# A change to a kernel

A Trainium2 kernel in raw Bass. Each change is traced through the code before it is run; then its result is given, and at the end why.

## The inputs

From the reference program:

~~~python
kernel_name = 'mk_conv_seq_d1_conv_nhwc768_a81cee'
_drawn_inputs = setup_inputs
def setup_inputs(seed: int = 0):
    np.random.seed(seed)
    _w = jnp.asarray
    def _rec_inputs():
        import jax
        import jax.numpy as jnp
        _gk = jax.random.key(seed)
        x = -4.65e-05 + 0.9999 * jax.random.normal(jax.random.fold_in(_gk, 1), (4, 128, 128, 768), jnp.float32)
        return x
    x = _rec_inputs()
    def _L0_conv_setup():
        import jax, jax.numpy as jnp
        import numpy as np
        B, H, W, C = (4, 128, 128, 768)
        NUM_BLOCKS = 8
        BLOCK = C // NUM_BLOCKS
        HSF = 1
        SCALE = 0.02
        LAMBD = 0.01
        HARD_FRAC = 1.0
        def softshrink(v, lambd):
            return jnp.where(v > lambd, v - lambd, jnp.where(v < -lambd, v + lambd, 0.0))
        key = jax.random.key(seed)
        ks = jax.random.split(key, 5)
        return {'x': jax.random.normal(ks[0], (B, H, W, C), dtype=jnp.float32), 'w1': SCALE * jax.random.normal(ks[1], (2, NUM_BLOCKS, BLOCK, BLOCK * HSF), dtype=jnp.float32), 'b1': SCALE * jax.random.normal(ks[2], (2, NUM_BLOCKS, BLOCK * HSF), dtype=jnp.float32), 'w2': SCALE * jax.random.normal(ks[3], (2, NUM_BLOCKS, BLOCK * HSF, BLOCK), dtype=jnp.float32), 'b2': SCALE * jax.random.normal(ks[4], (2, NUM_BLOCKS, BLOCK), dtype=jnp.float32)}
    _L0_conv_all = _L0_conv_setup()
    _L0_conv_in = {k: v for k, v in _L0_conv_all.items() if k in ('w1', 'b1', 'w2', 'b2', )}
    del _L0_conv_all
    return {
        "x": x,
        "L0_conv_w1": _L0_conv_in["w1"],
        "L0_conv_b1": _L0_conv_in["b1"],
        "L0_conv_w2": _L0_conv_in["w2"],
        "L0_conv_b2": _L0_conv_in["b2"],
    }
def setup_inputs(seed=0):
    import zlib
    import numpy as np
    out = dict(_drawn_inputs(seed))
    spreads = {}
    factors = {'L0_conv_b1': 8.0}
    for name, (base, spread) in spreads.items():
        noise = np.random.default_rng([zlib.crc32(name.encode()), seed]).standard_normal(out[name].shape)
        drawn = base * np.exp(spread * noise) if base else spread * noise
        out[name] = jnp.asarray(drawn.astype(out[name].dtype))
    for name, factor in factors.items():
        out[name] = (out[name] * factor).astype(out[name].dtype)
    return out
~~~

## The kernel

This version passes the check below.

~~~python
from contextlib import ExitStack
import concourse.bass as bass
from concourse import mybir
ACT = mybir.ActivationFunctionType
ALU = mybir.AluOpType
F32 = mybir.dt.float32
F32R = mybir.dt.float32r
B, H, W, C = 4, 128, 128, 768
NB = 8
CB = C // NB
LAMBD = 0.01
HC = H // 2 + 1
HS = H // 2 - 1
KW = W // 2 + 1
PAIRS = 2
STEPS = B * NB // PAIRS
CG = 4
NG = CB // CG
KU = 3
NU = 1 + (KW - 2) // KU
HG = 5
NF = HC // HG
STORE_AFTER = (3, 6, 9, 12)
LOADS = 4
STORES = 2 * len(STORE_AFTER)
WEIGHT_DMAS = 5
COLS = {}
_at = 0
for _name, _n in (("fwd_w", W), ("fwd_h", 2 * HC), ("inv_h", H), ("inv_w_even", W), ("inv_w_odd", W),
                  ("merge_even", H), ("merge_odd", H)):
    COLS[_name] = (_at, _at + _n)
    _at += _n
TABLE = _at
def transform_table():
    import numpy as np
    def cos(a, b):
        k = np.outer(a, b) % 128
        v = np.cos(2 * np.pi * k / 128)
        v[(k == 32) | (k == 96)] = 0.0
        return v
    def sin(a, b):
        return cos(a, b) * 0 + np.where(np.outer(a, b) % 64 == 0, 0.0, np.sin(2 * np.pi * (np.outer(a, b) % 128) / 128))
    n = np.arange(128)
    kw = np.arange(1, 64)
    kh = np.concatenate([np.arange(0, 65), -np.arange(1, 64)])
    fwd_w = np.zeros((128, 128))
    fwd_w[:, 0] = 1.0
    fwd_w[:, 1] = 1.0 - 2.0 * (n % 2)
    fwd_w[:, 2::2] = cos(n, kw)
    fwd_w[:, 3::2] = -sin(n, kw)
    half = np.arange(0, 65)
    fwd_h = np.concatenate([cos(n, half), sin(n, half)], 1)
    inv_h = np.concatenate([cos(kh, half), sin(kh, kw)], 1)
    inv_even = np.zeros((128, 128))
    inv_even[0] = 1.0
    inv_even[1] = 1.0 - 2.0 * (n % 2)
    inv_even[2::2] = 2.0 * cos(kw, n)
    inv_even[3::2] = -2.0 * sin(kw, n)
    inv_odd = np.zeros((128, 128))
    inv_odd[0] = -1.0
    inv_odd[1] = -(1.0 - 2.0 * (n % 2))
    inv_odd[2::2] = -2.0 * sin(kw, n)
    inv_odd[3::2] = -2.0 * cos(kw, n)
    flip = (kh[:, None] == -kh[None, :]) | ((kh[:, None] + kh[None, :]) == 128)
    eye = np.eye(128)
    merge_even = (eye + flip) / 2
    merge_odd = (eye - flip) / 2
    return np.concatenate([fwd_w / 128, fwd_h, inv_h, inv_even / 128, inv_odd / 128,
                           merge_even, merge_odd], 1).astype(np.float32)
def build(nc, x, w1, b1, w2, b2, table, out):
    with ExitStack() as ctx:
        def sb(name, shape, dt=F32):
            return ctx.enter_context(nc.sbuf_tensor(name, shape, dt))
        def sem(name):
            return ctx.enter_context(nc.semaphore(name))
        tab = sb("tab", [128, TABLE])
        xs = [sb(f"x{p}", [W, H, CB]) for p in range(PAIRS)]
        ydg = sb("ydg", [128, 128, CB])
        w1s = sb("w1s", [CB, 2, CB])
        w1n = sb("w1n", [CB, CB])
        b1s = sb("b1s", [CB, 2])
        w2r = sb("w2r", [CB + 1, 2, CB])
        w2i = sb("w2i", [CB, 2, CB])
        pcopy = [sb(f"pcopy{j}", [CB, KU, 2 * HC]) for j in range(2)]
        z = [sb(f"z{j}", [CB, 2, KU, H]) for j in range(2)]
        hid = [sb(f"hid{j}", [CB + 1, 2, KU, H]) for j in range(2)]
        clamped = [sb(f"clamped{j}", [128, KU, 2 * CB]) for j in range(2)]
        edge = sb("edge", [128, 2, 2, CB])
        vcopy = [sb(f"vcopy{j}", [W, HG, CB]) for j in range(3)]
        ps = ctx.enter_context(nc.psum_tensor("ps", [128, 8, 512], F32))
        table_loaded = sem("table_loaded")
        ones_set = sem("ones_set")
        x_loaded = [sem(f"x_loaded{p}") for p in range(PAIRS)]
        stored = [sem(f"stored{p}") for p in range(PAIRS)]
        weights_loaded = sem("weights_loaded")
        weights_ready = sem("weights_ready")
        line_done = sem("line_done")
        line_act = sem("line_act")
        line_dve = sem("line_dve")
        p_done = sem("p_done")
        q_done = sem("q_done")
        p_copied = sem("p_copied")
        z_ready = sem("z_ready")
        mix1r_done = sem("mix1r_done")
        mix1i_done = sem("mix1i_done")
        hid_ready = sem("hid_ready")
        mix2_done = sem("mix2_done")
        clamp_done = sem("clamp_done")
        shrunk = sem("shrunk")
        merge_done = sem("merge_done")
        merged = sem("merged")
        u_done = sem("u_done")
        v_done = sem("v_done")
        v_copied = sem("v_copied")
        plus_ready = sem("plus_ready")
        minus_ready = sem("minus_ready")
        y_ready = sem("y_ready")
        def mat(name):
            a, b = COLS[name]
            return tab[:, a:b]
        P_BANK, Q_BANK, O_BANK, M_BANK, E_BANK = 0, 1, 2, 4, 7
        def line_bank(stage, g):
            return (g + 2) % 8 if stage == 0 else g % 8
        def line_psum(bank):
            return ps[:, bank, :].rearrange("p (c k) -> p k c", c=CG)
        def odd_rows(g):
            return max(HG * g, 1), min(HG * g + HG, H // 2)
        def mirror(t, a, b):
            return t[:, H - a:H - b:-1, :]
        with nc.Block() as block:
            @block.sync
            def _(sp):
                sp.dma_start(tab[:], table).then_inc(table_loaded, 16)
                def load_x(n, b, p):
                    src = x[bass.ds(b, 1), :, :, bass.ds(n * CB, CB)].rearrange("o h w c -> (o w) h c")
                    for i in range(LOADS):
                        rows = slice(i * H // LOADS, (i + 1) * H // LOADS)
                        sp.dma_start(xs[p][:, rows, :], src[:, rows, :]).then_inc(x_loaded[p], 16)
                def load_weights(n):
                    one = bass.ds(n, 1)
                    sp.dma_start(w1s[:], w1[:, one].rearrange("r o i j -> (o i) r j")).then_inc(weights_loaded, 16)
                    sp.dma_start(b1s[:], b1[:, one].rearrange("r o (i z) -> (o i) r z", z=1)).then_inc(weights_loaded, 16)
                    sp.dma_start(w2r[0:CB], w2[:, one].rearrange("r o i j -> (o i) r j")).then_inc(weights_loaded, 16)
                    sp.dma_start(w2r[CB:CB + 1], b2[:, one].rearrange("r o j -> o r j")).then_inc(weights_loaded, 16)
                    sp.dma_start(w2i[:, 1, :], w2[0:1, one].rearrange("r o i j -> (r o i) j")).then_inc(weights_loaded, 16)
                with nc.allow_non_contiguous_dma(reason="biases, one element per partition"):
                    load_x(0, 0, 0)
                    load_weights(0)
                    load_x(0, 1, 1)
                    def step(t, last):
                        for p in range(PAIRS):
                            q = t * PAIRS + p
                            if p == PAIRS - 1 and not last:
                                sp.wait_ge(mix2_done, NU * q + NU)
                                load_weights((q + 1) // B)
                            b = q % B
                            dst = out[bass.ds(b, 1), :, :, bass.ds(q // B * CB, CB)].rearrange("o h w c -> (o w) h c")
                            a = 0
                            for g in STORE_AFTER:
                                e = HG * (g + 1)
                                sp.wait_ge(y_ready, NF * q + NF + g + 1)
                                sp.dma_start(dst[:, a:e, :], xs[p][:, a:e, :]).then_inc(stored[p], 16)
                                lo, hi = H - min(e, H // 2) + 1, H - max(a, 1) + 1
                                sp.dma_start(dst[:, lo:hi, :], xs[p][:, lo:hi, :]).then_inc(stored[p], 16)
                                a = e
                            sp.wait_ge(stored[p], (t + 1) * 16 * STORES)
                            if not last:
                                load_x((q + PAIRS) // B, (q + PAIRS) % B, p)
                    with sp.Fori(0, STEPS - 1) as t:
                        step(t, False)
                    step(STEPS - 1, True)
            @block.tensor
            def _(pe):
                def lines(q, t, p, stage):
                    src = xs[p] if stage == 0 else ydg
                    rhs = mat("fwd_w") if stage == 0 else mat("inv_h")
                    for g in range(NG):
                        bank = line_bank(stage, g)
                        if g >= 8:
                            freed = line_dve if g % 2 else line_act
                            pe.wait_ge(freed, NG * q + stage * NG // 2 + (g - 8) // 2 + 1)
                        elif stage == 0 and g % 2 == 0:
                            pe.wait_ge(y_ready, NF * q + NF - 4 + g // 2 + 1)
                        for j in range(CG):
                            mm = pe.matmul(ps[:, bank, j * 128:(j + 1) * 128], src[:, :, g * CG + j], rhs,
                                           start=True, stop=True)
                        mm.then_inc(line_done, 1)
                def lines_moved(q, stage):
                    n = NG * q + (stage + 1) * NG // 2
                    pe.wait_ge(line_act, n)
                    pe.wait_ge(line_dve, n)
                def fwd_h(q, v):
                    if v:
                        pe.wait_ge(z_ready, NU * q + v)
                    for part in range(2 if v else 1):
                        for k in range(KU if v else 2):
                            idx = 2 * (1 + KU * (v - 1) + k) + part if v else k
                            mm = pe.matmul(ps[0:CB, part, k * 2 * HC:(k + 1) * 2 * HC], ydg[:, idx, :], mat("fwd_h"),
                                           start=True, stop=True)
                        mm.then_inc((p_done, q_done)[part], 1)
                def mix1(q, v):
                    pe.wait_ge(z_ready, NU * q + v + 1)
                    if v:
                        pe.wait_ge(hid_ready, NU * q + v)
                    n = (KU if v else 2)
                    zr, zi = z[v % 2][:, 0, 0:n, :], z[v % 2][:, 1, 0:n, :]
                    o = [ps[0:CB, O_BANK + i, 0:n * H] for i in range(2)]
                    pe.matmul(o[0], w1s[:, 0, :], zr, start=True, stop=False)
                    pe.matmul(o[0], w1n[:], zi, start=False, stop=True).then_inc(mix1r_done, 1)
                    pe.matmul(o[1], w1s[:, 0, :], zi, start=True, stop=False)
                    pe.matmul(o[1], w1s[:, 1, :], zr, start=False, stop=True).then_inc(mix1i_done, 1)
                def mix2(q, v):
                    pe.wait_ge(hid_ready, NU * q + v + 1)
                    if v:
                        pe.wait_ge(shrunk, NU * q + v)
                    for k in range(KU if v else 2):
                        o = ps[:, M_BANK + k, 0:2 * CB]
                        pe.matmul(o, hid[v % 2][:, 0, k, :], w2r[:].rearrange("p r c -> p (r c)"),
                                  start=True, stop=False)
                        mm = pe.matmul(o, hid[v % 2][0:CB, 1, k, :], w2i[:].rearrange("p r c -> p (r c)"),
                                       start=False, stop=True)
                    mm.then_inc(mix2_done, 1)
                def merge(q):
                    pe.wait_ge(shrunk, NU * q + 1)
                    o = ps[:, E_BANK, 0:2 * CB].rearrange("p (k c) -> p k c", k=2)
                    pe.matmul(o, mat("merge_even"), edge[:, :, 0, :], start=True, stop=False)
                    pe.matmul(o, mat("merge_odd"), edge[:, :, 1, :], start=False, stop=True).then_inc(merge_done, 1)
                def rows(q, g):
                    bank = 2 * (g % 4)
                    if g >= 4:
                        pe.wait_ge(y_ready, NF * q + NF + g - 3)
                    a, b = odd_rows(g)
                    pe.matmul(ps[:, bank + 1, 0:(b - a) * CB], mat("inv_w_odd"),
                              ydg[:, HC + a - 1:HC + b - 1, :].rearrange("p h c -> p (h c)"),
                              start=True, stop=True).then_inc(v_done, 1)
                    pe.matmul(ps[:, bank, 0:HG * CB], mat("inv_w_even"),
                              ydg[:, HG * g:HG * g + HG, :].rearrange("p h c -> p (h c)"),
                              start=True, stop=True).then_inc(u_done, 1)
                pe.wait_ge(table_loaded, 16)
                pe.wait_ge(ones_set, 2)
                with pe.Fori(0, STEPS) as t:
                    for p in range(PAIRS):
                        q = t * PAIRS + p
                        pe.wait_ge(x_loaded[p], (t + 1) * 16 * LOADS)
                        lines(q, t, p, 0)
                        lines_moved(q, 0)
                        if p == 0:
                            pe.wait_ge(weights_ready, t + 1)
                        for v in range(NU + 2):
                            if v < NU:
                                fwd_h(q, v)
                            if 1 <= v <= NU:
                                mix1(q, v - 1)
                            if v >= 2:
                                mix2(q, v - 2)
                            if v == 4:
                                merge(q)
                        pe.wait_ge(shrunk, NU * q + NU)
                        pe.wait_ge(merged, q + 1)
                        lines(q, t, p, 1)
                        lines_moved(q, 1)
                        for g in range(NF):
                            rows(q, g)
            @block.scalar
            def _(act):
                def lines(q, stage):
                    for g in range(0, NG, 2):
                        act.wait_ge(line_done, 2 * NG * q + stage * NG + g + 1)
                        act.copy(ydg[:, :, g * CG:(g + 1) * CG], line_psum(line_bank(stage, g))).then_inc(line_act, 1)
                act.wait_ge(ones_set, 2)
                with act.Fori(0, STEPS) as t:
                    for p in range(PAIRS):
                        q = t * PAIRS + p
                        lines(q, 0)
                        if p == 0:
                            act.wait_ge(weights_loaded, (t + 1) * 16 * WEIGHT_DMAS)
                            act.mul(w1n[:], w1s[:, 1, :], -1.0)
                            act.mul(w2i[:, 0, :], w2r[0:CB, 1, :], -1.0).then_inc(weights_ready, 1)
                        for v in range(NU + 1):
                            if 1 <= v < NU:
                                act.wait_ge(p_done, NU * q + v + 1)
                                if v >= 2:
                                    act.wait_ge(z_ready, NU * q + v - 1)
                                act.copy(pcopy[v % 2][:].rearrange("p k n -> p (k n)"),
                                         ps[0:CB, P_BANK, 0:KU * 2 * HC]).then_inc(p_copied, 1)
                            if v >= 1:
                                u = v - 1
                                n = (KU if u else 2) * H
                                if u >= 2:
                                    act.wait_ge(mix2_done, NU * q + u - 1)
                                for i in range(2):
                                    act.wait_ge((mix1r_done, mix1i_done)[i], NU * q + u + 1)
                                    ins = act.activation(hid[u % 2][0:CB, i].rearrange("p k n -> p (k n)")[:, 0:n],
                                                         ps[0:CB, O_BANK + i, 0:n], ACT.Relu, bias=b1s[:, i:i + 1])
                                ins.then_inc(hid_ready, 1)
                            if v == 5:
                                act.wait_ge(merge_done, q + 1)
                                act.copy(ydg[:, 0:2, :].rearrange("p k c -> p (k c)"),
                                         ps[:, E_BANK, 0:2 * CB]).then_inc(merged, 1)
                        lines(q, 1)
                        for g in range(NF):
                            act.wait_ge(v_done, NF * q + g + 1)
                            if g >= 3:
                                act.wait_ge(y_ready, NF * q + NF + g - 2)
                            a, b = odd_rows(g)
                            act.copy(vcopy[g % 3][:, 0:b - a, :].rearrange("p h c -> p (h c)"),
                                     ps[:, 2 * (g % 4) + 1, 0:(b - a) * CB]).then_inc(v_copied, 1)
            @block.vector
            def _(dve):
                def lines(q, stage):
                    for g in range(1, NG, 2):
                        dve.wait_ge(line_done, 2 * NG * q + stage * NG + g + 1)
                        dve.tensor_copy(ydg[:, :, g * CG:(g + 1) * CG],
                                        line_psum(line_bank(stage, g))).then_inc(line_dve, 1)
                def modes(q, v):
                    zr, zi = z[v % 2][:, 0], z[v % 2][:, 1]
                    if v >= 2:
                        dve.wait_ge(mix1i_done, NU * q + v - 1)
                    if v == 0:
                        dve.wait_ge(p_done, NU * q + 1)
                        pp = ps[0:CB, P_BANK, 0:2 * 2 * HC].rearrange("p (k n) -> p k n", k=2)
                        dve.tensor_copy(zr[:, 0:2, 0:HC], pp[:, :, 0:HC])
                        dve.tensor_copy(zr[:, 0:2, HC:H], pp[:, :, 1:HC - 1])
                        dve.tensor_scalar(zi[:, 0:2, 0:HC], pp[:, :, HC:2 * HC], -1.0, None, ALU.mult)
                        dve.tensor_copy(zi[:, 0:2, HC:H], pp[:, :, HC + 1:2 * HC - 1]).then_inc(z_ready, 1)
                        return
                    pc = pcopy[v % 2]
                    pq = ps[0:CB, Q_BANK, 0:KU * 2 * HC].rearrange("p (k n) -> p k n", k=KU)
                    dve.wait_ge(p_copied, (NU - 1) * q + v)
                    dve.wait_ge(q_done, (NU - 1) * q + v)
                    dve.tensor_tensor(zr[:, :, 0:HC], pq[:, :, HC:2 * HC], pc[:, :, 0:HC], ALU.add)
                    dve.tensor_tensor(zr[:, :, HC:H], pc[:, :, 1:HC - 1], pq[:, :, HC + 1:2 * HC - 1], ALU.subtract)
                    dve.tensor_tensor(zi[:, :, 0:HC], pq[:, :, 0:HC], pc[:, :, HC:2 * HC], ALU.subtract)
                    dve.tensor_tensor(zi[:, :, HC:H], pq[:, :, 1:HC - 1], pc[:, :, HC + 1:2 * HC - 1],
                                      ALU.add).then_inc(z_ready, 1)
                def shrink(q, v):
                    n = KU if v else 2
                    d = ps[:, M_BANK:M_BANK + n, 0:2 * CB]
                    c = clamped[v % 2][:, 0:n, :]
                    if v:
                        lo = 2 * (1 + KU * (v - 1))
                        dst = ydg[:, lo:lo + 2 * KU, :].rearrange("p (k r) c -> p k (r c)", r=2)
                    else:
                        dst = edge[:].rearrange("p k r c -> p k (r c)")
                    dve.wait_ge(mix2_done, NU * q + v + 1)
                    if v >= 2:
                        dve.wait_ge(shrunk, NU * q + v - 1)
                    dve.tensor_scalar(c, d, LAMBD, -LAMBD, ALU.min, ALU.max).then_inc(clamp_done, 1)
                    dve.wait_ge(clamp_done, NU * q + v + 1)
                    dve.tensor_tensor(dst, d, c, ALU.subtract).then_inc(shrunk, 1)
                def finish(q, p, g):
                    a, b = odd_rows(g)
                    xm = mirror(xs[p], a, b)
                    u = ps[:, 2 * (g % 4), 0:HG * CB].rearrange("p (h c) -> p h c", c=CB)
                    dve.wait_ge(v_copied, NF * q + g + 1)
                    dve.tensor_tensor(xm, xm, vcopy[g % 3][:, 0:b - a, :], ALU.subtract).then_inc(minus_ready, 1)
                    xp = xs[p][:, HG * g:HG * g + HG, :]
                    dve.wait_ge(u_done, NF * q + g + 1)
                    dve.wait_ge(plus_ready, NF * q + g + 1)
                    dve.tensor_tensor(xp, u, xp, ALU.add)
                    dve.wait_ge(minus_ready, NF * q + g + 1)
                    dve.tensor_tensor(xm, u[:, a - HG * g:b - HG * g, :], xm, ALU.add).then_inc(y_ready, 1)
                dve.memset(hid[0][CB:CB + 1, 0], 1.0).then_inc(ones_set, 1)
                dve.memset(hid[1][CB:CB + 1, 0], 1.0).then_inc(ones_set, 1)
                dve.memset(clamped[0][0:1, 0, 0:1], 0.0).then_inc(y_ready, NF)
                dve.wait_ge(y_ready, NF)
                with dve.Fori(0, STEPS) as t:
                    for p in range(PAIRS):
                        q = t * PAIRS + p
                        lines(q, 0)
                        for v in range(NU + 2):
                            if v < NU:
                                modes(q, v)
                            if v >= 2:
                                shrink(q, v - 2)
                        lines(q, 1)
                        for g in range(NF):
                            finish(q, p, g)
            @block.gpsimd
            def _(pool):
                with pool.Fori(0, STEPS) as t:
                    for p in range(PAIRS):
                        q = t * PAIRS + p
                        for g in range(NF):
                            a, b = odd_rows(g)
                            xp = xs[p][:, a:b, :]
                            pool.wait_ge(v_copied, NF * q + g + 1)
                            pool.tensor_tensor(xp, xp, vcopy[g % 3][:, 0:b - a, :], ALU.add).then_inc(plus_ready, 1)
def kernel(x, L0_conv_w1, L0_conv_b1, L0_conv_w2, L0_conv_b2):
    import numpy as np
    import concourse.bacc as bacc
    from concourse.bass_utils import run_bass_kernel_spmd
    nc = bacc.Bacc("TRN2", target_bir_lowering=False, num_devices=1)
    arrays = {"x": x, "w1": L0_conv_w1, "b1": L0_conv_b1, "w2": L0_conv_w2, "b2": L0_conv_b2,
              "table": transform_table()}
    arrays = {name: np.ascontiguousarray(a) for name, a in arrays.items()}
    args = [nc.dram_tensor(f"in_{name}", a.shape, mybir.dt.from_np(a.dtype), kind="ExternalInput").ap()
            for name, a in arrays.items()]
    out = nc.dram_tensor("out", (B, H, W, C), F32, kind="ExternalOutput").ap()
    build(nc, *args, out)
    r = run_bass_kernel_spmd(nc, [{f"in_{name}": a for name, a in arrays.items()}], core_ids=[0])
    return r.results[0]["out"]
~~~

## The check

Each version is built for the chip and then run in the instruction-level simulator with its race detector on. The run must end, and the outputs must be finite and agree with the reference within bounds. A version can fail by a data race, a semaphore race, a deadlock, NaN or inf, wrong values, a read of memory that it has not written, or a refusal by the build. The simulator fills memory that was never written with NaN and refuses most reads of bytes that still belong to an earlier tile.

## Change 1, to the kernel above

~~~diff
--- before.py
+++ after.py
@@ -24,6 +24,7 @@
 LOADS = 4
 STORES = 2 * len(STORE_AFTER)
 WEIGHT_DMAS = 5
+LAG1, LAG2 = 2, 3
 COLS = {}
 _at = 0
 for _name, _n in (("fwd_w", W), ("fwd_h", 2 * HC), ("inv_h", H), ("inv_w_even", W), ("inv_w_odd", W),
@@ -77,12 +78,15 @@
         xs = [sb(f"x{p}", [W, H, CB]) for p in range(PAIRS)]
         ydg = sb("ydg", [128, 128, CB])
         w1s = sb("w1s", [CB, 2, CB])
-        w1n = sb("w1n", [CB, CB])
+        w1hi = sb("w1hi", [CB, 3, CB], F32R)
+        w1lo = sb("w1lo", [CB, 3, CB], F32R)
         b1s = sb("b1s", [CB, 2])
         w2r = sb("w2r", [CB + 1, 2, CB])
         w2i = sb("w2i", [CB, 2, CB])
         pcopy = [sb(f"pcopy{j}", [CB, KU, 2 * HC]) for j in range(2)]
         z = [sb(f"z{j}", [CB, 2, KU, H]) for j in range(2)]
+        zhi = [sb(f"zhi{j}", [CB, 2, KU, H], F32R) for j in range(2)]
+        zlo = [sb(f"zlo{j}", [CB, 2, KU, H], F32R) for j in range(2)]
         hid = [sb(f"hid{j}", [CB + 1, 2, KU, H]) for j in range(2)]
         clamped = [sb(f"clamped{j}", [128, KU, 2 * CB]) for j in range(2)]
         edge = sb("edge", [128, 2, 2, CB])
@@ -93,7 +97,8 @@
         x_loaded = [sem(f"x_loaded{p}") for p in range(PAIRS)]
         stored = [sem(f"stored{p}") for p in range(PAIRS)]
         weights_loaded = sem("weights_loaded")
-        weights_ready = sem("weights_ready")
+        w1hi_ready = sem("w1hi_ready")
+        w1lo_ready = sem("w1lo_ready")
         line_done = sem("line_done")
         line_act = sem("line_act")
         line_dve = sem("line_dve")
@@ -101,6 +106,8 @@
         q_done = sem("q_done")
         p_copied = sem("p_copied")
         z_ready = sem("z_ready")
+        zhi_ready = sem("zhi_ready")
+        zlo_ready = sem("zlo_ready")
         mix1r_done = sem("mix1r_done")
         mix1i_done = sem("mix1i_done")
         hid_ready = sem("hid_ready")
@@ -118,7 +125,18 @@
         def mat(name):
             a, b = COLS[name]
             return tab[:, a:b]
-        P_BANK, Q_BANK, O_BANK, M_BANK, E_BANK = 0, 1, 2, 4, 7
+        O_BANK, M_BANK, E_BANK = 4, 6, 0
+        M_STEP = 320
+        mixed = ps[:, M_BANK:M_BANK + 2, :].rearrange("p b n -> p (b n)")[:, 0:3 * M_STEP].rearrange(
+            "p (k n) -> p k n", k=KU)[:, :, 0:2 * CB]
+        def p_bank(v):
+            return 2 * (v % 2)
+        def q_bank(v):
+            return 2 * (v % 2) + 1
+        def count(v):
+            return KU if v else 2
+        def kws(v):
+            return 2 + KU * (v - 1) if v else 0
         def line_bank(stage, g):
             return (g + 2) % 8 if stage == 0 else g % 8
         def line_psum(bank):
@@ -151,7 +169,7 @@
                         for p in range(PAIRS):
                             q = t * PAIRS + p
                             if p == PAIRS - 1 and not last:
-                                sp.wait_ge(mix2_done, NU * q + NU)
+                                sp.wait_ge(mix2_done, KW * q + KW)
                                 load_weights((q + 1) // B)
                             b = q % B
                             dst = out[bass.ds(b, 1), :, :, bass.ds(q // B * CB, CB)].rearrange("o h w c -> (o w) h c")
@@ -190,36 +208,39 @@
                     pe.wait_ge(line_act, n)
                     pe.wait_ge(line_dve, n)
                 def fwd_h(q, v):
-                    if v:
-                        pe.wait_ge(z_ready, NU * q + v)
+                    if v >= 2:
+                        pe.wait_ge(z_ready, NU * q + v - 1)
                     for part in range(2 if v else 1):
-                        for k in range(KU if v else 2):
-                            idx = 2 * (1 + KU * (v - 1) + k) + part if v else k
-                            mm = pe.matmul(ps[0:CB, part, k * 2 * HC:(k + 1) * 2 * HC], ydg[:, idx, :], mat("fwd_h"),
+                        bank = (p_bank, q_bank)[part](v)
+                        for k in range(count(v)):
+                            idx = 2 * (kws(v) + k - 1) + part if v else k
+                            mm = pe.matmul(ps[0:CB, bank, k * 2 * HC:(k + 1) * 2 * HC], ydg[:, idx, :], mat("fwd_h"),
                                            start=True, stop=True)
                         mm.then_inc((p_done, q_done)[part], 1)
                 def mix1(q, v):
-                    pe.wait_ge(z_ready, NU * q + v + 1)
+                    pe.wait_ge(zlo_ready, NU * q + v + 1)
                     if v:
                         pe.wait_ge(hid_ready, NU * q + v)
-                    n = (KU if v else 2)
-                    zr, zi = z[v % 2][:, 0, 0:n, :], z[v % 2][:, 1, 0:n, :]
-                    o = [ps[0:CB, O_BANK + i, 0:n * H] for i in range(2)]
-                    pe.matmul(o[0], w1s[:, 0, :], zr, start=True, stop=False)
-                    pe.matmul(o[0], w1n[:], zi, start=False, stop=True).then_inc(mix1r_done, 1)
-                    pe.matmul(o[1], w1s[:, 0, :], zi, start=True, stop=False)
-                    pe.matmul(o[1], w1s[:, 1, :], zr, start=False, stop=True).then_inc(mix1i_done, 1)
+                    n = count(v)
+                    for i, (terms, done) in enumerate(((((0, 0), (2, 1)), mix1r_done), (((0, 1), (1, 0)), mix1i_done))):
+                        passes = []
+                        for wj, zj in terms:
+                            hi, lo = zhi[v % 2][:, zj, 0:n, :], zlo[v % 2][:, zj, 0:n, :]
+                            passes += [(w1lo[:, wj, :], hi), (w1hi[:, wj, :], lo), (w1hi[:, wj, :], hi)]
+                        for j, (w, m) in enumerate(passes):
+                            mm = pe.matmul(ps[0:CB, O_BANK + i, 0:n * H], w, m, start=(j == 0),
+                                           stop=(j == len(passes) - 1))
+                        mm.then_inc(done, 1)
                 def mix2(q, v):
                     pe.wait_ge(hid_ready, NU * q + v + 1)
                     if v:
                         pe.wait_ge(shrunk, NU * q + v)
-                    for k in range(KU if v else 2):
-                        o = ps[:, M_BANK + k, 0:2 * CB]
+                    for k in range(count(v)):
+                        o = mixed[:, k, :]
                         pe.matmul(o, hid[v % 2][:, 0, k, :], w2r[:].rearrange("p r c -> p (r c)"),
                                   start=True, stop=False)
-                        mm = pe.matmul(o, hid[v % 2][0:CB, 1, k, :], w2i[:].rearrange("p r c -> p (r c)"),
-                                       start=False, stop=True)
-                    mm.then_inc(mix2_done, 1)
+                        pe.matmul(o, hid[v % 2][0:CB, 1, k, :], w2i[:].rearrange("p r c -> p (r c)"),
+                                  start=False, stop=True).then_inc(mix2_done, 1)
                 def merge(q):
                     pe.wait_ge(shrunk, NU * q + 1)
                     o = ps[:, E_BANK, 0:2 * CB].rearrange("p (k c) -> p k c", k=2)
@@ -245,16 +266,16 @@
                         lines(q, t, p, 0)
                         lines_moved(q, 0)
                         if p == 0:
-                            pe.wait_ge(weights_ready, t + 1)
-                        for v in range(NU + 2):
+                            pe.wait_ge(w1hi_ready, t + 1)
+                            pe.wait_ge(w1lo_ready, t + 1)
+                        for v in range(NU + LAG2):
                             if v < NU:
                                 fwd_h(q, v)
-                            if 1 <= v <= NU:
-                                mix1(q, v - 1)
-                            if v >= 2:
-                                mix2(q, v - 2)
-                            if v == 4:
-                                merge(q)
+                            if LAG1 <= v < NU + LAG1:
+                                mix1(q, v - LAG1)
+                            if v >= LAG2:
+                                mix2(q, v - LAG2)
+                        merge(q)
                         pe.wait_ge(shrunk, NU * q + NU)
                         pe.wait_ge(merged, q + 1)
                         lines(q, t, p, 1)
@@ -274,29 +295,34 @@
                         lines(q, 0)
                         if p == 0:
                             act.wait_ge(weights_loaded, (t + 1) * 16 * WEIGHT_DMAS)
-                            act.mul(w1n[:], w1s[:, 1, :], -1.0)
-                            act.mul(w2i[:, 0, :], w2r[0:CB, 1, :], -1.0).then_inc(weights_ready, 1)
-                        for v in range(NU + 1):
+                            act.copy(w1hi[:, 0:2, :], w1s[:])
+                            act.mul(w1hi[:, 2, :], w1s[:, 1, :], -1.0)
+                            act.mul(w2i[:, 0, :], w2r[0:CB, 1, :], -1.0).then_inc(w1hi_ready, 1)
+                        for v in range(NU + LAG1):
                             if 1 <= v < NU:
                                 act.wait_ge(p_done, NU * q + v + 1)
                                 if v >= 2:
                                     act.wait_ge(z_ready, NU * q + v - 1)
                                 act.copy(pcopy[v % 2][:].rearrange("p k n -> p (k n)"),
-                                         ps[0:CB, P_BANK, 0:KU * 2 * HC]).then_inc(p_copied, 1)
-                            if v >= 1:
-                                u = v - 1
-                                n = (KU if u else 2) * H
+                                         ps[0:CB, p_bank(v), 0:KU * 2 * HC]).then_inc(p_copied, 1)
+                            if v < NU:
+                                act.wait_ge(z_ready, NU * q + v + 1)
+                                if v >= 2:
+                                    act.wait_ge(mix1i_done, NU * q + v - 1)
+                                act.copy(zhi[v % 2][:, :, 0:count(v), :], z[v % 2][:, :, 0:count(v), :]).then_inc(zhi_ready, 1)
+                            if v >= LAG1:
+                                u = v - LAG1
+                                n = count(u) * H
                                 if u >= 2:
-                                    act.wait_ge(mix2_done, NU * q + u - 1)
+                                    act.wait_ge(mix2_done, KW * q + kws(u - 1))
                                 for i in range(2):
                                     act.wait_ge((mix1r_done, mix1i_done)[i], NU * q + u + 1)
                                     ins = act.activation(hid[u % 2][0:CB, i].rearrange("p k n -> p (k n)")[:, 0:n],
                                                          ps[0:CB, O_BANK + i, 0:n], ACT.Relu, bias=b1s[:, i:i + 1])
                                 ins.then_inc(hid_ready, 1)
-                            if v == 5:
-                                act.wait_ge(merge_done, q + 1)
-                                act.copy(ydg[:, 0:2, :].rearrange("p k c -> p (k c)"),
-                                         ps[:, E_BANK, 0:2 * CB]).then_inc(merged, 1)
+                        act.wait_ge(merge_done, q + 1)
+                        act.copy(ydg[:, 0:2, :].rearrange("p k c -> p (k c)"),
+                                 ps[:, E_BANK, 0:2 * CB]).then_inc(merged, 1)
                         lines(q, 1)
                         for g in range(NF):
                             act.wait_ge(v_done, NF * q + g + 1)
@@ -315,17 +341,17 @@
                 def modes(q, v):
                     zr, zi = z[v % 2][:, 0], z[v % 2][:, 1]
                     if v >= 2:
-                        dve.wait_ge(mix1i_done, NU * q + v - 1)
+                        dve.wait_ge(zlo_ready, NU * q + v - 1)
                     if v == 0:
                         dve.wait_ge(p_done, NU * q + 1)
-                        pp = ps[0:CB, P_BANK, 0:2 * 2 * HC].rearrange("p (k n) -> p k n", k=2)
+                        pp = ps[0:CB, p_bank(0), 0:2 * 2 * HC].rearrange("p (k n) -> p k n", k=2)
                         dve.tensor_copy(zr[:, 0:2, 0:HC], pp[:, :, 0:HC])
                         dve.tensor_copy(zr[:, 0:2, HC:H], pp[:, :, 1:HC - 1])
                         dve.tensor_scalar(zi[:, 0:2, 0:HC], pp[:, :, HC:2 * HC], -1.0, None, ALU.mult)
                         dve.tensor_copy(zi[:, 0:2, HC:H], pp[:, :, HC + 1:2 * HC - 1]).then_inc(z_ready, 1)
                         return
                     pc = pcopy[v % 2]
-                    pq = ps[0:CB, Q_BANK, 0:KU * 2 * HC].rearrange("p (k n) -> p k n", k=KU)
+                    pq = ps[0:CB, q_bank(v), 0:KU * 2 * HC].rearrange("p (k n) -> p k n", k=KU)
                     dve.wait_ge(p_copied, (NU - 1) * q + v)
                     dve.wait_ge(q_done, (NU - 1) * q + v)
                     dve.tensor_tensor(zr[:, :, 0:HC], pq[:, :, HC:2 * HC], pc[:, :, 0:HC], ALU.add)
@@ -334,20 +360,21 @@
                     dve.tensor_tensor(zi[:, :, HC:H], pq[:, :, 1:HC - 1], pc[:, :, HC + 1:2 * HC - 1],
                                       ALU.add).then_inc(z_ready, 1)
                 def shrink(q, v):
-                    n = KU if v else 2
-                    d = ps[:, M_BANK:M_BANK + n, 0:2 * CB]
-                    c = clamped[v % 2][:, 0:n, :]
-                    if v:
-                        lo = 2 * (1 + KU * (v - 1))
-                        dst = ydg[:, lo:lo + 2 * KU, :].rearrange("p (k r) c -> p k (r c)", r=2)
-                    else:
-                        dst = edge[:].rearrange("p k r c -> p k (r c)")
-                    dve.wait_ge(mix2_done, NU * q + v + 1)
                     if v >= 2:
                         dve.wait_ge(shrunk, NU * q + v - 1)
-                    dve.tensor_scalar(c, d, LAMBD, -LAMBD, ALU.min, ALU.max).then_inc(clamp_done, 1)
-                    dve.wait_ge(clamp_done, NU * q + v + 1)
-                    dve.tensor_tensor(dst, d, c, ALU.subtract).then_inc(shrunk, 1)
+                    pieces = [(0, 2), (2, 3)] if v == NU - 1 else [(0, count(v))]
+                    for j, (a, b) in enumerate(pieces):
+                        d, c = mixed[:, a:b, :], clamped[v % 2][:, a:b, :]
+                        if v:
+                            lo = 2 * (kws(v) - 1)
+                            dst = ydg[:, lo + 2 * a:lo + 2 * b, :].rearrange("p (k r) c -> p k (r c)", r=2)
+                        else:
+                            dst = edge[:].rearrange("p k r c -> p k (r c)")
+                        dve.wait_ge(mix2_done, KW * q + kws(v) + b)
+                        dve.tensor_scalar(c, d, LAMBD, -LAMBD, ALU.min, ALU.max).then_inc(clamp_done, 1)
+                        dve.wait_ge(clamp_done, (NU + 1) * q + v + j + 1)
+                        ins = dve.tensor_tensor(dst, d, c, ALU.subtract)
+                    ins.then_inc(shrunk, 1)
                 def finish(q, p, g):
                     a, b = odd_rows(g)
                     xm = mirror(xs[p], a, b)
@@ -368,19 +395,29 @@
                     for p in range(PAIRS):
                         q = t * PAIRS + p
                         lines(q, 0)
-                        for v in range(NU + 2):
+                        for v in range(NU + LAG2):
                             if v < NU:
                                 modes(q, v)
-                            if v >= 2:
-                                shrink(q, v - 2)
+                            if v >= LAG2:
+                                shrink(q, v - LAG2)
                         lines(q, 1)
                         for g in range(NF):
                             finish(q, p, g)
             @block.gpsimd
             def _(pool):
                 with pool.Fori(0, STEPS) as t:
+                    pool.wait_ge(w1hi_ready, t + 1)
+                    pool.tensor_tensor(w1lo[:, 0:2, :], w1s[:], w1hi[:, 0:2, :], ALU.subtract)
+                    pool.tensor_tensor(w1lo[:, 2, :], w1hi[:, 1, :], w1s[:, 1, :], ALU.subtract).then_inc(w1lo_ready, 1)
                     for p in range(PAIRS):
                         q = t * PAIRS + p
+                        for v in range(NU):
+                            pool.wait_ge(zhi_ready, NU * q + v + 1)
+                            if v >= 2:
+                                pool.wait_ge(mix1i_done, NU * q + v - 1)
+                            n = count(v)
+                            pool.tensor_tensor(zlo[v % 2][:, :, 0:n, :], z[v % 2][:, :, 0:n, :],
+                                               zhi[v % 2][:, :, 0:n, :], ALU.subtract).then_inc(zlo_ready, 1)
                         for g in range(NF):
                             a, b = odd_rows(g)
                             xp = xs[p][:, a:b, :]
~~~

### Trace

1. Hunks in order.
- `LAG1, LAG2 = 2, 3`: deeper pipeline.
- `w1n` replaced by F32R `w1hi`, `w1lo`; new F32R `zhi`, `zlo`.
- `weights_ready` replaced by `w1hi_ready`, `w1lo_ready`; new `zhi_ready`, `zlo_ready`.
- Banks: P 0/2, Q 1/3, O 4–5, `mixed` 6–7, E 0.
- SP weight reload waits `mix2_done >= KW*q+KW`.
- PE: `fwd_h` wait relaxed; `mix1` six passes per bank; `mix2` increments per k; `merge` after the loop.
- ACT: writes `w1hi`, `zhi`; new `mix2_done` count; merge copy after the loop.
- DVE: `modes` waits `zlo_ready`; `shrink` split in two pieces for v = NU−1.
- Pool: writes `w1lo`, `zlo`.

2. Constants. CB=96, HC=65, KW=65, KU=3, NU=1+63//3=22. `mix2_done` per q: 2+21·3=65=KW. `clamp_done` per q: 21+2=23=NU+1; the wait for v=21 is 22, then 23, matching. `kws(v)+count(v)`: v=0 gives 2, v=1 gives 5, v=21 gives 62+3=65. `idx` for v=1,k=0: 2·(2−1)=2, as the old 2·(1+0)=2; v=21,k=2,part 1: 2·63+1=127. The counts agree.

3. SBUF bytes per partition. tab 898·4=3592; xs 98304; ydg 49152; w1s 768; w1hi+w1lo 2304; b1s 8; w2r, w2i 1536; pcopy 3120; z, zhi, zlo 18432; hid 6144; clamped 4608; edge 1536; vcopy 5760. About 195,300, far under roughly 208 KiB (212,992).

4. Geometry of `mixed`. Banks 6–7 flatten to 1024 columns. k=0: 0–191 (bank 6); k=1: 320–511 (bank 6, ends on the edge); k=2: 640–831 (bank 7, columns 128–319). No matmul crosses a bank. Does k=1's `start=True` spoil k=0? It clears bank 6's bits only; k=0's group is already complete and its data stays. Correct.

5. The split `shrink` at v=21. Piece (0,2) waits `65q+62+2` and reads bank 6 while PE may write k=2 in bank 7: different banks. Piece (2,3) waits `65q+65`. For other v, `b=count(v)` waits the whole group. For v ≥ 1 `mix2` waits `shrunk >= NU*q+v`, and after v=21 PE waits `shrunk >= NU*q+NU` before `lines(q, t, p, 1)`; the final subtract carries it, and VectorE is a FIFO queue. In piece 1, `clamped[1][:,0:2]` is read by the first subtract, and piece 2 writes `[:,2:3]`: disjoint.

6. P/Q double buffering. `fwd_h(v)` writes the banks of v−2 after `z_ready >= NU*q+v−1`, that is `modes(v−2)` done. `modes(v−2)` waited `p_copied`, so ACT's read of P is covered too. v=0,1 write banks 0–3 after `lines_moved`. Bank conflict between ACT on P(v) and DVE on Q(v): banks 0/1 or 2/3, distinct. At v=0 only DVE reads bank 0.

7. `merge` in bank 0, after the loop. Last use: `fwd_h(20)`, read by ACT's pcopy. PE's `mix1(20)` waited `zlo_ready` 21 ← `zhi_ready` ← `z_ready` 21 ← `p_copied`. Covered. ACT's copy into `ydg[:,0:2]` waits `merge_done`, later in PE order than `fwd_h(0)`, which read those rows. `lines(q,t,p,1)` starts after `shrunk` 22 and `merged`; ACT's O-bank reads are covered by `mix2(21)` waiting `hid_ready` 22.

8. `z`, `zhi`, `zlo`. `modes(v)` overwrites `z[v%2]` after `zlo_ready >= NU*q+v−1`: Pool(v−2) has read it, and Pool waited ACT's copy. For v=0,1 of the next q, `shrink(21)` ← `mix2` ← `hid` ← `mix1(21)` ← `zlo_ready` 22 orders it. ACT's `zhi` write waits `mix1i_done >= v−1`, `mix1(v−2)`. Pool's `zlo` write waits the same; for v<2, `zhi_ready` comes from ACT, which already waited `mix1i_done` 22 of the previous q. At v=0 only `0:count(0)` is written and read. `mix1` waits `zlo_ready`, implying `zhi`.

9. Deadlock test. PE trip v: `fwd_h(v)` needs modes(v−2); `mix1(v−2)` needs zlo(v−2), hid(v−3); `mix2(v−3)` needs hid(v−3), shrink(v−4). ACT trip v: pcopy(v) needs fwd_h(v); zhi(v) needs modes(v), mix1(v−2); hid(v−2) needs `mix2_done >= kws(v−3)`, all of mix2(v−4), issued in PE trip v−1. hid(v−3) is in ACT trip v−1, behind zhi(v−1), needing modes(v−1), which needs fwd_h(v−1), pcopy(v−1), zlo(v−3), and in DVE order shrink(v−5) ← mix2(v−5) in PE trip v−2. shrink(v−4) follows modes(v−1) and needs mix2(v−4), PE trip v−1. Every need lies in an earlier trip or earlier in the same trip: no cycle. u=2: `kws(1)=2`, mix2(0) done, right for `hid[0]`.

10. Weights. ACT writes `w1hi` after `weights_loaded`; `w1hi_ready` rides on the third instruction, on the `w2i` mul, in ScalarE's FIFO queue, and writes are to disjoint bytes. Pool writes `w1lo` after `w1hi_ready`. Overwrite in step t+1: `weights_loaded` follows SP's wait on `mix2_done` 65q+65 for p=1, past all `mix1`. `w1s` reload: Pool's reads ended before `w1lo_ready`, which PE waited. Weight schedule: reload at q=2t+1 loads `(q+1)//4`; unchanged. The two Pool ops write disjoint slices of `w1lo` and read neither's output. Pool order: w1lo at trip start follows the `xp` adds of the previous q; ACT's `w1hi_ready` comes after its own finish loop, no cycle.

11. Values. Real: w0·zr + (−w1)·zi with terms (0,0),(2,1); imaginary: w0·zi + w1·zr with (0,1),(1,0). `w1lo[:,2] = hi1 − w1s1 = −lo1`, matching `w1hi[:,2] = −hi1`. Passes lo·hi, hi·lo, hi·hi omit only lo·lo, negligible. `start=(j == 0)` opens each bank once.

12. Operand legality. ACT and Pool write F32R tiles in SBUF; Pool mixes F32 and F32R inputs and touches no PSUM. Matmul operands are both F32R, M=96 from partition 0, output 384 or 256 columns within one bank. Access patterns have three free dims. The Trainium skill ("PSUM — Partial Sum Buffer") mentions float32r matmuls forcing col_grp while clearing partitions 0–95 for the written quadrants, which suits M=96. Whether ScalarE or GpSimd may produce float32r, or Pool may read it, the Trainium skill does not say; the printed lines cannot settle it, so it stays a residual build risk.

13. Shared bank question at the pair boundary. Next q's stage-0 lines use banks 2–7, 0, 1 under the unchanged `y_ready` waits; the new bank roles end before stage 1. Nothing moved there.

14. Weighing. No wait count, bank overlap or first read was found open. The riskiest new accesses are `fwd_h(v)` rewriting banks of v−2, closed by `pe.wait_ge(z_ready, NU * q + v - 1)`, and DVE reading bank 6 during PE's bank-7 write, closed by the 640-column offset of k=2. The remaining risk is a refusal of the F32R operands on Pool or ACT. The forecast is a pass.

Verdict before the run: it passes the check (chance of passing: 66 in 100).

### Result

The version passed the check.

## Why change 1 passed

A near version failed with a data race:

~~~text
PsumBankConflict: PSUM bank conflict (core 0): DVE READ(ps) and the earlier PE WRITE(ps) both use PSUM bank 6, partitions 0-31, and nothing orders them: the earlier instruction is PE instruction #616 and engine DVE is only synchronized with PE instructions through #614.
Prior Instruction I-1150 :  PE Matmult out=[dt.float32@ps_set+3392:[[4096, 128], [1, 192]]] in=[dt.float32@w2i_set:[[192, 96], [1, 192]], dt.float32@hid1_set+512:[[768, 96], [1, 128]]] start_tensor_calc=False stop_tensor_calc=True tile_size=(128, 128) tile_position=(0, 0)  update:S[mix2_done]++1
[cut]
~~~

From that version to this one:

~~~diff
--- before.py
+++ after.py
@@ -363,5 +363,5 @@
                     if v >= 2:
                         dve.wait_ge(shrunk, NU * q + v - 1)
-                    pieces = [(k, k + 1) for k in range(KU)] if v == NU - 1 else [(0, count(v))]
+                    pieces = [(0, 2), (2, 3)] if v == NU - 1 else [(0, count(v))]
                     for j, (a, b) in enumerate(pieces):
                         d, c = mixed[:, a:b, :], clamped[v % 2][:, a:b, :]
@@ -373,5 +373,5 @@
                         dve.wait_ge(mix2_done, KW * q + kws(v) + b)
                         dve.tensor_scalar(c, d, LAMBD, -LAMBD, ALU.min, ALU.max).then_inc(clamp_done, 1)
-                        dve.wait_ge(clamp_done, (NU - 1 + KU) * q + v + j + 1)
+                        dve.wait_ge(clamp_done, (NU + 1) * q + v + j + 1)
                         ins = dve.tensor_tensor(dst, d, c, ALU.subtract)
                     ins.then_inc(shrunk, 1)
~~~

The weakest place is the last `shrink` (v = 21), the only one where VectorE reads `mixed` while `mix2` of the same v may still be writing. With `M_STEP = 320`, k=0 takes columns 0–191 and k=1 takes 320–511, both in bank 6. k=2 starts at 640, in bank 7.

`pieces = [(0, 2), (2, 3)]` cuts on that bank edge. The first piece waits `mix2_done >= KW * q + kws(v) + b` = 65q+64, both bank-6 groups, so only bank 7 can be under write.

The near version cut per k. Its piece (0,1) waited for only 65q+63 and read bank 6 while k=1 could be written there. The message fits: offset 3392 = 6·512 + 320 is k=1; `hid1_set+512` = 384 + 128 is `hid[1][0:CB, 1, 1, :]`; #614 lies two matmuls before #616, the end of k=0. The reader is likely the clamp `tensor_scalar`; the message does not print it.

The rule comes from the message and the Trainium skill ("PSUM — Partial Sum Buffer"): two engines on one bank and quadrant collide even at disjoint columns, with an error and wrong data. The simulator pass settles nothing about the float32r operands on a chip (not run).

The trace in hindsight. The forecast was right. Steps 4 and 5 decided it: the bank map of `mixed`, and piece (0,2) waiting for 65q+64 before reading bank 6. Step 14 credits the 640-column offset of k=2, which the near version had too; what differs is the grouping of k=0 with k=1 in one piece.

Step 6 is false in "v=0,1 write banks 0–3": v=0 writes bank 0 only, v=1 writes banks 2 and 3, and bank 1 is first written at v=2. The ordering argument is unaffected. Step 12's "three free dims" holds only as an upper bound: the `zhi` copy and the `zlo` subtract have three, the `mix1` matmul operands have fewer.

The result settles the open doubt of step 12: the build accepts F32R operands on ScalarE and Pool.

To carry over. When several matmul outputs are packed into shared PSUM banks and a reader is started on part of them early, compute each output's bank from its column offset. Check that the reader is ordered, here by its wait count, after every matmul writing that bank and quadrant that does not itself wait for the reader, not only after those writing the columns it reads.
